# A change to a kernel

A Trainium2 kernel in raw Bass. Each change is traced through the code before it is run; then its result is given, and at the end why.

## The inputs

From the reference program:

~~~python
kernel_name = 'mk_cond_resid_d1_seqx_r2_bba3f0'
_drawn_inputs = setup_inputs
def setup_inputs(seed: int=0):
    np.random.seed(seed)
    _w = jnp.asarray
    def _rec_inputs():
        import jax
        import jax.numpy as jnp
        _rk = jax.random.key(seed)
        x = -0.000125 + 0.9999 * jax.random.normal(jax.random.fold_in(_rk, 1), (16, 512, 512), jnp.float32)
        _lenS = 512 - jax.random.randint(jax.random.fold_in(_rk, 7), (16,), 0, max(1, 512 // 4) + 1, jnp.int32)
        _lenS2 = 512 - jax.random.randint(jax.random.fold_in(_rk, 8), (16,), 0, max(1, 512 // 4) + 1, jnp.int32)
        cond_1024 = -0.00493535 + 1.00056 * jax.random.normal(jax.random.fold_in(_rk, 11), (16, 512), jnp.float32)
        return (x, cond_1024)
    x, cond_1024 = _rec_inputs()
    def _L0_cond_setup():
        import jax, jax.numpy as jnp
        import numpy as np
        import math
        N, T, D, H = (64, 256, 512, 512)
        key = jax.random.key(seed)
        k1, k2, k3, k4 = jax.random.split(key, 4)
        x = jax.random.normal(k1, (N, T, D), dtype=jnp.float32)
        h0 = jax.random.normal(k2, (N, H), dtype=jnp.float32)
        Wx = jax.random.normal(k3, (D, 4 * H), dtype=jnp.float32) / math.sqrt(D)
        Wh = jax.random.normal(k4, (H, 4 * H), dtype=jnp.float32) / math.sqrt(H)
        b = jnp.zeros((4 * H,), dtype=jnp.float32)
        return {'x': x, 'h0': h0, 'Wx': Wx, 'Wh': Wh, 'b': b}
    _L0_cond_all = _L0_cond_setup()
    _L0_cond_in = {k: v for k, v in _L0_cond_all.items() if k in ('Wx', 'Wh', 'b')}
    del _L0_cond_all
    return {'x': x, 'cond_1024': cond_1024, 'L0_cond_Wx': _L0_cond_in['Wx'], 'L0_cond_Wh': _L0_cond_in['Wh'], 'L0_cond_b': _L0_cond_in['b']}
def setup_inputs(seed=0):
    import zlib
    import numpy as np
    out = dict(_drawn_inputs(seed))
    spreads = {'L0_cond_b': (0.0, 0.1)}
    factors = {}
    for name, (base, spread) in spreads.items():
        noise = np.random.default_rng([zlib.crc32(name.encode()), seed]).standard_normal(out[name].shape)
        drawn = base * np.exp(spread * noise) if base else spread * noise
        out[name] = jnp.asarray(drawn.astype(out[name].dtype))
    for name, factor in factors.items():
        out[name] = (out[name] * factor).astype(out[name].dtype)
    return out
~~~

## The kernel

This version passes the check below. Lines that stand in the diff are not repeated here, as marked.

~~~python
from contextlib import ExitStack
import concourse.bass as bass
from concourse import mybir
ALU = mybir.AluOpType
ACT = mybir.ActivationFunctionType
AX = mybir.AxisListType
F32 = mybir.dt.float32
F16 = mybir.dt.float16
I32 = mybir.dt.int32
TINY = 2.0 ** -60
# ... lines 11 to 27 stand in the diff
        def psum(name, shape, dt):
            return ctx.enter_context(nc.psum_tensor(name, shape, dt))
        def sem(name):
            return ctx.enter_context(nc.semaphore(name))
        w32 = {k: sb(f"{k}32", [128, C, NG * Q, GL], F32) for k in ("wx", "wh")}
        w_high = {k: sb(f"{k}_high", [128, C, NG * Q, GL], F16) for k in ("wx", "wh")}
        w_low = {k: sb(f"{k}_low", [128, C, NG * Q, GL], F16) for k in ("wx", "wh")}
        b_rows = sb("b_rows", [33, NG * Q, GL], F32)
        b_high = sb("b_high", [33, NG * Q, GL], F16)
        b_halves = sb("b_halves", [128, NG * Q, GL], F16)
        b_sel = sb("b_sel", [128, 32], F32)
        b_ones = [sb(f"b_ones{i}", [128, 32], F16) for i in range(2)]
        h0_feat = sb("h0_feat", [128, C, B], F32)
        ones = sb("ones", [128, 128], F32)
        w_tops = sb("w_tops", [128, 2, C], F32)
        tops = sb("tops", [128, 4], F32)
        bounds = sb("bounds", [128, 4], F32)
        exponents = sb("exponents", [128, 4], I32)
        scale_bits = sb("scale_bits", [128, 4], I32)
        inverse_bits = sb("inverse_bits", [128, 4], I32)
        wx_scale, wh_scale, b_full_scale, h0_scale = (scale_bits[:, n:n + 1].bitcast(F32) for n in range(4))
        wx_inverse, wh_inverse = (inverse_bits[:, n:n + 1].bitcast(F32) for n in range(2))
        half_scale = sb("half_scale", [128, 3], F32)
        top_scale = sb("top_scale", [128, 1], F32)
        b_cap = sb("b_cap", [128, 1], F32)
        h0_cap = sb("h0_cap", [128, 1], F32)
        b_scale = sb("b_scale", [128, 1], F32)
        factors = sb("factors", [128, 5], F32)
        x_tops = sb("x_tops", [128, 4], F32)
        x_top = sb("x_top", [128, 1], F32)
        x_bound = sb("x_bound", [128, 1], F32)
        x_exponent = sb("x_exponent", [128, 1], I32)
        x_scale_bits = sb("x_scale_bits", [128, 1], I32)
        acc_scale = sb("acc_scale", [128, 1], F32)
# ... lines 62 to 71 stand in the diff
        gates = [[sb(f"gates{p}{n}", [128, 5, 2 * B], F32) for n in range(NG)] for p in range(2)]
        products = [sb(f"products{n}", [128, 2, 2 * B], F32) for n in range(NG)]
        o_gate = [sb(f"o_gate{n}", [128, 2 * B], F32) for n in range(NG)]
        cell_tanh = [sb(f"cell_tanh{n}", [128, 2 * B], F32) for n in range(NG)]
        acc = [[psum(f"acc{p}{n}", [128, 512], F32) for n in range(NG)] for p in range(2)]
        sums = psum("sums", [128, 512], F32)
        w_loaded = {k: [sem(f"{k}_loaded{c}") for c in range(C)] for k in ("wx", "wh")}
        b_loaded = sem("b_loaded")
        h0_loaded = sem("h0_loaded")
        x_loaded = [sem(f"x_loaded{i}") for i in range(2)]
        out_free = [sem(f"out_free{i}") for i in range(2)]
        ones_ready = sem("ones_ready")
        zeroed = sem("zeroed")
        dve_setup = sem("dve_setup")
        tops_ready = sem("tops_ready")
        sums_ready = sem("sums_ready")
        wx_scale_ready = sem("wx_scale_ready")
        wh_scale_ready = sem("wh_scale_ready")
        wx_high_done = sem("wx_high_done")
        wh_high_done = sem("wh_high_done")
# ... lines 92 to 103 stand in the diff
        preact_ready = sem("preact_ready")
        gates_ready = sem("gates_ready")
# ... lines 106 to 111 stand in the diff
        block = ctx.enter_context(nc.Block())
        @block.sync
        def _(sp):
            sp.dma_start(x_ring[0][:], x[:, 0:CHUNK, :]).then_inc(x_loaded[0], 16)
# ... lines 116 to 133 stand in the diff
            pool.wait_ge(zeroed, 1)
# ... lines 135 to 177 stand in the diff
            act.dma_start(b_rows[32:33], bias).then_inc(b_loaded, 16)
            act.dma_start(h0_feat[:], h0).then_inc(h0_loaded, 16)
            for c in range(C):
                act.dma_start(w32["wh"][:, c], wh[:, c]).then_inc(w_loaded["wh"][c], 16)
            def high_of_w(k, n, c, done):
                act.activation(w_high[k][:, c, :, 0:64], w32[k][:, c, :, 0:64], ACT.Copy, scale=scale_bits[:, n:n + 1].bitcast(F32))
                act.activation(w_high[k][:, c, :, 64:GL], w32[k][:, c, :, 64:GL], ACT.Copy, scale=half_scale[:, n:n + 1])\
                    .then_inc(done, 1)
            act.wait_ge(wx_scale_ready, 1)
            for c in range(C):
                high_of_w("wx", 0, c, wx_high_done)
# ... lines 189 to 211 stand in the diff
            pe.wait_ge(x_top_ready, 1)
            pe.matmul(sums[:, 8:9], ones[:], x_top[:], start=True, stop=True).then_inc(x_sum_ready, 1)
            pe.wait_ge(tops_ready, 1)
            pe.matmul(sums[:, 0:1], ones[:], tops[:, 0:1], start=True, stop=True).then_inc(sums_ready, 1)
            pe.wait_ge(tops_ready, 2)
            pe.matmul(sums[:, 1:4], ones[:], tops[:, 1:4], start=True, stop=True).then_inc(sums_ready, 1)
            def input_part(slot, chunk, par, n):
                for c in range(C):
                    for w in (w_high["wx"], w_low["wx"]):
                        for j in range(Q):
                            pe.matmul(acc[par][n][32 * j:32 * j + 32, 0:GL], x_halves[:, slot, c], w[:, c, n * Q + j],
                                      start=(c == 0 and w is w_high["wx"]), stop=False, skip_group_check=True)
# ... lines 224 to 259 stand in the diff
            def then(ins):
                count[0] += 1
                ins.then_inc(dve_setup, 1)
                dve.wait_ge(dve_setup, count[0])
            def search_w(k, n, c):
                dve.wait_ge(w_loaded[k][c], 16)
                dve.tensor_reduce(w_tops[:, n, c:c + 1], w32[k][:, c], AX.XY, ALU.max, apply_absolute_value=True)\
                    .then_inc(dve_setup, 1)
                count[0] += 1
            def scale_of(a, b):
                then(dve.tensor_scalar(bounds[:, a:b], sums[:, a:b], TINY, None, ALU.max))
                then(dve.tensor_scalar(exponents[:, a:b], bounds[:, a:b].bitcast(I32), 0x7F800000, None, ALU.bitwise_and))
                dve.tensor_scalar(scale_bits[:, a:b], exponents[:, a:b], -1.0, float((127 + 14 + 127) << 23), ALU.mult, ALU.add)
                then(dve.tensor_scalar(inverse_bits[:, a:b], exponents[:, a:b], float(-(14 << 23)), None, ALU.add))
            def low_of_w(k, n, c, high_done, done):
                dve.wait_ge(high_done, c + 1)
                dve.scalar_tensor_tensor(w_low[k][:, c, :, 0:64], w32[k][:, c, :, 0:64], scale_bits[:, n:n + 1].bitcast(F32),
                                         w_high[k][:, c, :, 0:64], ALU.mult, ALU.subtract)
                dve.scalar_tensor_tensor(w_low[k][:, c, :, 64:GL], w32[k][:, c, :, 64:GL], half_scale[:, n:n + 1],
# ... lines 279 to 285 stand in the diff
            then(dve.tensor_reduce(tops[:, 3:4], h0_feat[:], AX.XY, ALU.max, apply_absolute_value=True))
            for c in range(C):
                search_w("wx", 0, c)
            dve.wait_ge(dve_setup, count[0])
            dve.tensor_reduce(tops[:, 0:1], w_tops[:, 0], AX.X, ALU.max).then_inc(tops_ready, 1)
            search_w("wh", 1, 0)
            dve.wait_ge(sums_ready, 1)
            scale_of(0, 1)
            dve.tensor_scalar(half_scale[:, 0:1], wx_scale, 0.5, None, ALU.mult).then_inc(wx_scale_ready, 1)
            dve.wait_ge(wx_scale_ready, 1)
            for c in range(1, C):
                search_w("wh", 1, c)
                low_of_w("wx", 0, c - 1, wx_high_done, wx_low_done)
            dve.wait_ge(dve_setup, count[0])
            dve.tensor_reduce(tops[:, 1:2], w_tops[:, 1], AX.X, ALU.max).then_inc(tops_ready, 1)
            low_of_w("wx", 0, C - 1, wx_high_done, wx_low_done)
            dve.wait_ge(sums_ready, 2)
            scale_of(1, 4)
            dve.tensor_scalar(half_scale[:, 1:2], wh_scale, 0.5, None, ALU.mult).then_inc(wh_scale_ready, 1)
            then(dve.tensor_scalar(b_cap[:], b_full_scale, 2.0 ** 14, None, ALU.mult))
            then(dve.tensor_scalar(top_scale[:], wh_scale, 2.0 ** 13, b_cap[:], ALU.mult, ALU.min))
            then(dve.tensor_scalar(b_scale[:], b_full_scale, top_scale[:], None, ALU.min))
            dve.tensor_scalar(half_scale[:, 2:3], b_scale[:], 0.5, None, ALU.mult)
            dve.tensor_scalar(h0_cap[:], wh_scale, h0_scale, None, ALU.mult)
            dve.tensor_copy(factors[:, 0:1], wx_inverse)
            dve.tensor_scalar(factors[:, 1:2], wh_inverse, 0.5, None, ALU.mult)
            dve.tensor_copy(factors[:, 2:3], wh_inverse)
            dve.tensor_scalar(factors[:, 3:4].bitcast(I32), b_scale[:].bitcast(I32), -1.0, float(254 << 23), ALU.mult, ALU.add)
            then(dve.memset(factors[:, 4:5], 1.0))
            def x_bound_of():
                dve.tensor_scalar(x_bound[:], sums[:, 8:9], TINY, None, ALU.max).then_inc(scale_step, 1)
            def x_exponent_of():
                dve.tensor_scalar(x_exponent[:], x_bound[:].bitcast(I32), 0x7F800000, None, ALU.bitwise_and).then_inc(scale_step, 1)
            def x_scale_of():
                dve.tensor_scalar(x_scale_bits[:], x_exponent[:], -1.0, float((127 + 14 + 127) << 23), ALU.mult, ALU.add)\
                    .then_inc(scale_step, 1)
            def acc_scale_of():
                dve.tensor_scalar(acc_scale[:], x_scale_bits[:].bitcast(F32), wx_scale, top_scale[:], ALU.mult, ALU.min)\
                    .then_inc(scale_step, 1)
            def scales_of(par):
                dve.tensor_scalar(scales[par][:], factors[:], acc_scale[:], None, ALU.mult).then_inc(scale_step, 1)
            def inverses_of(par):
                dve.tensor_scalar(inverses[par][:], scales[par][:].bitcast(I32), -1.0, float(254 << 23), ALU.mult, ALU.add)\
                    .then_inc(x_scale_ready, 1)
            dve.wait_ge(x_sum_ready, 1)
            x_bound_of()
            dve.wait_ge(scale_step, 1)
            x_exponent_of()
            dve.wait_ge(scale_step, 2)
            x_scale_of()
            dve.wait_ge(scale_step, 3)
            acc_scale_of()
            dve.wait_ge(scale_step, 4)
            then(dve.tensor_scalar(acc_scale[:], acc_scale[:], h0_cap[:], None, ALU.min))
            scales_of(0)
# ... lines 341 to 349 stand in the diff
                                       None, ALU.mult))
            dve.tensor_copy(b_halves[0:1], b_high[0:1]).then_inc(b_ready, 1)
            dve.scalar_tensor_tensor(b_halves[32:33, :, 0:64], b_rows[32:33, :, 0:64], b_scale[32:33],
# ... lines 353 to 438 stand in the diff
    from concourse.bass_utils import run_bass_kernel_spmd
    nc = bacc.Bacc("TRN2", target_bir_lowering=False, num_devices=1)
    x = np.asarray(inputs["x"])
    T = x.shape[1]
    def features_first(a):
        return a.reshape(B, -1, Q, C, 32).transpose(2, 4, 1, 3, 0).reshape(128, -1, C * B)
    def weight_tiles(w):
# ... lines 446 to 452 stand in the diff
        "b": np.asarray(inputs["L0_cond_b"]).reshape(G, Q, NG, 2, 32)[list(GATE_ORDER)].transpose(2, 1, 0, 3, 4).reshape(1, NG * Q, 256),
    }
    arrays, args = {}, []
    for name, a in laid.items():
        a = np.ascontiguousarray(a)
        arrays[f"in_{name}"] = a
        args.append(nc.dram_tensor(f"in_{name}", a.shape, mybir.dt.from_np(a.dtype), kind="ExternalInput").ap())
    args.append(nc.dram_tensor("out_0", (128, T, C * B), F32, kind="ExternalOutput").ap())
    lstm_kernel(nc, *args)
    r = run_bass_kernel_spmd(nc, [arrays], core_ids=[0])
    y = np.asarray(r.results[0]["out_0"])
    return np.ascontiguousarray(y.reshape(Q, 32, T, C, B).transpose(4, 2, 0, 3, 1).reshape(B, T, Q * C * 32))
~~~

## The check

Each version is built for the chip and then run in the instruction-level simulator with its race detector on. The run must end, and the outputs must be finite and agree with the reference within bounds. A version can fail by a data race, a semaphore race, a deadlock, NaN or inf, wrong values, a read of memory that it has not written, or a refusal by the build. The simulator fills memory that was never written with NaN and refuses most reads of bytes that still belong to an earlier tile. The race detector takes semaphore waits and drains, with what follows from them, as order. Queue order serves between TensorE's matmuls and transposes, except in the row-tile case below; on another engine it does not order a compute instruction's write after an earlier compute instruction's read, whatever the distance. It also counts as data races, when nothing orders them, two engines on one PSUM bank and 32-partition quadrant, reads included; two matmuls from different row tiles of one tiling mode into one bank and quadrant; and two Pool instructions in which different Q7 cores both read or both write the same 16 partitions, the cores being counted from each operand's start partition. A wait on an engine's compute instruction covers its earlier compute instructions. Most reads of SBUF or PSUM bytes last written under another tensor's name are refused, padding included.

## Change 1, to the kernel above

~~~diff
--- before.py
+++ after.py
@@ -11,17 +11,16 @@
 G, Q, C, B = 4, 4, 4, 16
 NG = 2
 CHUNK = 16
-PARTS = ((0, 1), (2, 3))
+QUARTER = 4
+QUARTERS = CHUNK // QUARTER
 GATE_ORDER = (3, 1, 0, 2)
 def lstm_kernel(nc, x, h0, wx, wh, bias, out):
     P, T = out.shape[0], out.shape[1]
     F = C * B
     CHUNKS = T // CHUNK
-    TURNS = CHUNKS // 2
-    STEPS = 2 * CHUNK
     HALF = CHUNK // 2
     GL = 256
-    assert P == 128 and T % STEPS == 0 and x.shape[1] == T + STEPS
+    assert P == 128 and T % CHUNK == 0 and CHUNKS >= 2 and x.shape[1] == T
     with ExitStack() as ctx:
         def sb(name, shape, dt):
             return ctx.enter_context(nc.sbuf_tensor(name, shape, dt))
@@ -62,10 +61,9 @@
         scales = [sb(f"scales{i}", [128, 5], F32) for i in range(2)]
         inverses = [sb(f"inverses{i}", [128, 5], I32) for i in range(2)]
         x_ring = [sb(f"x_ring{i}", [128, CHUNK, F], F32) for i in range(2)]
-        x_scaled = sb("x_scaled", [128, 4, F], F32)
         x_halves = sb("x_halves", [128, CHUNK, C, 2, B], F16)
         out_ring = [sb(f"out_ring{i}", [128, HALF, F], F32) for i in range(2)]
-        h_halves = [sb(f"h_halves{i}", [128, C, 2, B], F16) for i in range(2)]
+        h_halves = [sb(f"h_halves{i}", [128, C, 3, B], F16) for i in range(2)]
         h_feat = [sb(f"h_feat{i}", [128, C, B], F32) for i in range(2)]
         turned = [sb(f"turned{n}", [128, 8, 2, B], F32) for n in range(NG)]
         preact = [sb(f"preact{n}", [128, 8, B], F32) for n in range(NG)]
@@ -92,12 +90,12 @@
         wx_low_done = sem("wx_low_done")
         wh_low_done = sem("wh_low_done")
         b_ready = sem("b_ready")
+        x_tops_done = sem("x_tops_done")
         x_top_ready = sem("x_top_ready")
         x_sum_ready = sem("x_sum_ready")
         x_scale_ready = sem("x_scale_ready")
         scale_step = sem("scale_step")
-        x_high_done = sem("x_high_done")
-        x_scaled_done = sem("x_scaled_done")
+        x_high_ready = sem("x_high_ready")
         x_ready = sem("x_ready")
         acc_ready = sem("acc_ready")
         turned_ready = sem("turned_ready")
@@ -106,6 +104,7 @@
         products_ready = sem("products_ready")
         cell_ready = sem("cell_ready")
         cell_tanh_ready = sem("cell_tanh_ready")
+        h_high_ready = sem("h_high_ready")
         h_feat_ready = sem("h_feat_ready")
         h_ready = sem("h_ready")
         out_ready = sem("out_ready")
@@ -116,18 +115,16 @@
             for c in range(C):
                 sp.dma_start(w32["wx"][:, c], wx[:, c]).then_inc(w_loaded["wx"][c], 16)
             sp.dma_start(x_ring[1][:], x[:, CHUNK:2 * CHUNK, :]).then_inc(x_loaded[1], 16)
-            with sp.Fori(0, TURNS) as i:
-                for par in range(2):
-                    for half in range(2):
-                        sp.wait_ge(out_ready, i * STEPS + (par * CHUNK + (half + 1) * HALF))
-                        sp.dma_start(out[:, bass.ds(i * STEPS + (par * CHUNK + half * HALF), HALF), :], out_ring[half][:])\
-                            .then_inc(out_free[half], 16)
-                    sp.dma_start(x_ring[par][:], x[:, bass.ds(i * STEPS + (par * CHUNK + STEPS), CHUNK), :])\
-                        .then_inc(x_loaded[par], 16)
+            for chunk in range(CHUNKS):
+                for half in range(2):
+                    first = chunk * CHUNK + half * HALF
+                    sp.wait_ge(out_ready, first + HALF)
+                    sp.dma_start(out[:, first:first + HALF, :], out_ring[half][:]).then_inc(out_free[half], 16)
+                if chunk + 2 < CHUNKS:
+                    first = (chunk + 2) * CHUNK
+                    sp.dma_start(x_ring[chunk % 2][:], x[:, first:first + CHUNK, :]).then_inc(x_loaded[chunk % 2], 16)
             for half in range(2):
                 sp.wait_ge(out_free[half], 16 * CHUNKS + 1)
-            for par in range(2):
-                sp.wait_ge(x_loaded[par], 16 * (TURNS + 1))
         @block.gpsimd
         def _(pool):
             pool.memset(b_sel[:], 0.0).then_inc(zeroed, 1)
@@ -135,43 +132,15 @@
             pool.memset(b_sel[0:1, 0:B], 1.0).then_inc(zeroed, 1)
             pool.wait_ge(zeroed, 2)
             pool.memset(b_sel[32:33, 0:B], 1.0).then_inc(zeroed, 1)
-            pool.wait_ge(zeroed, 3)
             pool.memset(ones[:], 1.0).then_inc(ones_ready, 1)
             pool.memset(b_halves[:], 0.0).then_inc(zeroed, 1)
             pool.memset(tops[:], 0.0).then_inc(zeroed, 1)
             for p in range(2):
+                pool.memset(h_halves[p][:], 0.0).then_inc(zeroed, 1)
                 for n in range(NG):
                     pool.memset(gates[p][n][:], 0.0).then_inc(zeroed, 1)
             for half in range(2):
                 pool.memset(out_ring[half][:], 0.0).then_inc(out_free[half], 1)
-            pool.wait_ge(zeroed, 9)
-            def halves_of_x(par, q, nth, ready):
-                source = x_ring[par][:, 4 * q:4 * q + 4, :].rearrange("p t (c b) -> p (t c) b", b=B)
-                target = x_halves[:, 4 * q:4 * q + 4].rearrange("p t c s b -> p (t c) s b")
-                scaled = x_scaled[:].rearrange("p t (c b) -> p (t c) b", b=B)
-                pool.tensor_scalar(target[:, :, 0, :], source, scales[par][:, 0:1], None, ALU.mult).then_inc(x_high_done, 1)
-                pool.wait_ge(x_ready, ready)
-                pool.tensor_scalar(scaled, source, scales[par][:, 0:1], None, ALU.mult).then_inc(x_scaled_done, 1)
-                pool.wait_ge(x_high_done, nth)
-                pool.wait_ge(x_scaled_done, nth)
-                pool.tensor_tensor(target[:, :, 1, :], scaled, target[:, :, 0, :], ALU.subtract).then_inc(x_ready, 1)
-            def bias_scale(par):
-                pool.tensor_scalar(b_ones[par][:], b_sel[:], scales[par][:, 3:4], None, ALU.mult).then_inc(x_ready, 1)
-            pool.wait_ge(x_loaded[0], 16)
-            pool.wait_ge(x_scale_ready, 1)
-            bias_scale(0)
-            for q in range(4):
-                halves_of_x(0, q, q + 1, q + 1)
-            with pool.Fori(0, TURNS) as i:
-                for k in range(2):
-                    par = 1 - k
-                    pool.wait_ge(x_loaded[par], (i + 1) * 16 + 16 * k)
-                    pool.wait_ge(x_scale_ready, i * 2 + (k + 2))
-                    for q in range(4):
-                        pool.wait_ge(acc_ready, i * NG * STEPS + NG * (k * CHUNK + 4 * q + 4))
-                        if q == 0:
-                            bias_scale(par)
-                        halves_of_x(par, q, i * 8 + (4 * k + q + 5), i * 10 + (5 * k + q + 6))
         @block.scalar
         def _(act):
             act.dma_start(b_rows[0:1], bias).then_inc(b_loaded, 16)
@@ -189,23 +158,36 @@
             act.wait_ge(wh_scale_ready, 1)
             for c in range(C):
                 high_of_w("wh", 1, c, wh_high_done)
+            def high_of_x(chunk, q):
+                steps = slice(QUARTER * q, QUARTER * q + QUARTER)
+                act.activation(x_halves[:, steps, :, 0, :], x_ring[chunk % 2][:, steps, :].rearrange("p t (c b) -> p t c b", b=B),
+                               ACT.Copy, scale=scales[chunk % 2][:, 0:1]).then_inc(x_high_ready, 1)
             rescale = [act.alloc_register(f"rescale{p}") for p in range(2)]
+            act.wait_ge(x_loaded[0], 16)
             act.wait_ge(x_scale_ready, 1)
+            high_of_x(0, 0)
+            high_of_x(0, 1)
             act.reg_load(rescale[0], inverses[0][0:1, 4:5])
-            with act.Fori(0, TURNS) as i:
-                for s in range(STEPS):
-                    par = s % 2
-                    chunk = s // CHUNK
-                    for n in range(NG):
-                        act.wait_ge(preact_ready, i * NG * STEPS + (NG * s + n + 1))
-                        act.activation(gates[par][n][:, 1:5, :], preact[n][:].rearrange("p (g c) b -> p g (c b)", g=G), ACT.Tanh,
-                                       scale=rescale[chunk]).then_inc(gates_ready, 1)
-                        act.wait_ge(cell_ready, i * NG * STEPS + (NG * s + n + 1))
-                        act.activation(cell_tanh[n][:], gates[1 - par][n][:, 0, :], ACT.Tanh, scale=0.5)\
-                            .then_inc(cell_tanh_ready, 1)
-                    if s % CHUNK == CHUNK - 2:
-                        act.wait_ge(x_scale_ready, i * 2 + (chunk + 2))
-                        act.reg_load(rescale[1 - chunk], inverses[1 - chunk][0:1, 4:5])
+            for t in range(T):
+                par = t % 2
+                chunk, at = divmod(t, CHUNK)
+                for n in range(NG):
+                    act.wait_ge(preact_ready, NG * t + n + 1)
+                    act.activation(gates[par][n][:, 1:5, :], preact[n][:].rearrange("p (g c) b -> p g (c b)", g=G), ACT.Tanh,
+                                   scale=rescale[chunk % 2]).then_inc(gates_ready, 1)
+                for n in range(NG):
+                    act.wait_ge(cell_ready, NG * t + n + 1)
+                    act.activation(cell_tanh[n][:], gates[1 - par][n][:, 0, :], ACT.Tanh, scale=0.5)\
+                        .then_inc(cell_tanh_ready, 1)
+                if at in (0, 1):
+                    high_of_x(chunk, at + 2)
+                if at in (13, 14) and chunk + 1 < CHUNKS:
+                    if at == 13:
+                        act.wait_ge(x_loaded[(chunk + 1) % 2], 16 * ((chunk + 1) // 2 + 1))
+                        act.wait_ge(x_scale_ready, chunk + 2)
+                    high_of_x(chunk + 1, at - 13)
+                    if at == 14:
+                        act.reg_load(rescale[(chunk + 1) % 2], inverses[(chunk + 1) % 2][0:1, 4:5])
         @block.tensor
         def _(pe):
             pe.wait_ge(ones_ready, 1)
@@ -224,36 +206,46 @@
                 for j in range(Q):
                     pe.matmul(acc[par][n][32 * j:32 * j + 32, 0:GL], b_ones[chunk][:], b_halves[:, n * Q + j],
                               start=False, stop=False, skip_group_check=True)
-            def recurrent_part(par, n, of):
+            def recurrent_low(par, n, of):
                 for c in of:
-                    for w in (w_high["wh"], w_low["wh"]):
-                        for j in range(Q):
-                            last = pe.matmul(acc[par][n][32 * j:32 * j + 32, 0:GL], h_halves[1 - par][:, c], w[:, c, n * Q + j],
-                                             start=False, stop=(c == C - 1 and w is w_low["wh"]), skip_group_check=True)
+                    for j in range(Q):
+                        pe.matmul(acc[par][n][32 * j:32 * j + 32, 0:GL], h_halves[1 - par][:, c, 0:2], w_low["wh"][:, c, n * Q + j],
+                                  start=False, stop=False, skip_group_check=True)
+            def recurrent_high(par, n, of):
+                for c in of:
+                    for j in range(Q):
+                        last = pe.matmul(acc[par][n][32 * j:32 * j + 32, 0:GL], h_halves[1 - par][:, c, 1:3], w_high["wh"][:, c, n * Q + j],
+                                         start=False, stop=c == C - 1, skip_group_check=True)
                 return last
             pe.wait_ge(wx_low_done, C)
             pe.wait_ge(b_ready, 2)
-            pe.wait_ge(x_ready, 2)
+            pe.wait_ge(x_ready, 1)
             for n in range(NG):
                 input_part(0, 0, 0, n)
             pe.wait_ge(wh_low_done, C)
-            with pe.Fori(0, TURNS) as i:
-                for s in range(STEPS):
-                    par = s % 2
-                    pe.wait_ge(h_ready, i * NG * STEPS + (NG * s + 1))
+            for t in range(T):
+                par = t % 2
+                chunk, at = divmod(t, CHUNK)
+                pe.wait_ge(h_high_ready, NG * t + 1)
+                recurrent_low(par, 0, (0, 1))
+                recurrent_low(par, 1, (0, 1))
+                pe.wait_ge(h_ready, NG * t + 1)
+                recurrent_high(par, 0, (0, 1))
+                pe.wait_ge(h_high_ready, NG * t + 2)
+                recurrent_low(par, 0, (2, 3))
+                pe.wait_ge(h_ready, NG * t + 2)
+                recurrent_high(par, 0, (2, 3)).then_inc(acc_ready, 1)
+                recurrent_high(par, 1, (0, 1))
+                recurrent_low(par, 1, (2, 3))
+                recurrent_high(par, 1, (2, 3)).then_inc(acc_ready, 1)
+                if at == 9 and chunk + 1 < CHUNKS:
+                    pe.wait_ge(x_top_ready, chunk + 2)
+                    pe.matmul(sums[:, 8:9], ones[:], x_top[:], start=True, stop=True).then_inc(x_sum_ready, 1)
+                if t + 1 < T:
+                    if (t + 1) % QUARTER == 0:
+                        pe.wait_ge(x_ready, (t + 1) // QUARTER + 1)
                     for n in range(NG):
-                        recurrent_part(par, n, PARTS[0])
-                    pe.wait_ge(h_ready, i * NG * STEPS + (NG * s + 2))
-                    for n in range(NG):
-                        recurrent_part(par, n, PARTS[1]).then_inc(acc_ready, 1)
-                    if s % CHUNK == 9:
-                        pe.wait_ge(x_top_ready, i * 2 + (s // CHUNK + 2))
-                        pe.matmul(sums[:, 8:9], ones[:], x_top[:], start=True, stop=True).then_inc(x_sum_ready, 1)
-                    following = s + 1
-                    if following % 4 == 0:
-                        pe.wait_ge(x_ready, i * 10 + (5 * (following // CHUNK) + following // 4 % 4 + 2))
-                    for n in range(NG):
-                        input_part(following % CHUNK, following // CHUNK % 2, 1 - par, n)
+                        input_part((t + 1) % CHUNK, (t + 1) // CHUNK % 2, 1 - par, n)
         @block.vector
         def _(dve):
             count = [0]
@@ -279,7 +271,7 @@
                                          w_high[k][:, c, :, 64:GL], ALU.mult, ALU.subtract).then_inc(done, 1)
             dve.wait_ge(x_loaded[0], 16)
             dve.tensor_reduce(x_top[:], x_ring[0][:], AX.XY, ALU.max, apply_absolute_value=True).then_inc(x_top_ready, 1)
-            dve.wait_ge(zeroed, 9)
+            dve.wait_ge(zeroed, 11)
             dve.wait_ge(b_loaded, 32)
             then(dve.tensor_reduce(tops[0:1, 2:3], b_rows[0:1], AX.XY, ALU.max, apply_absolute_value=True))
             dve.wait_ge(h0_loaded, 16)
@@ -341,9 +333,11 @@
             dve.wait_ge(scale_step, 5)
             inverses_of(0)
             dve.wait_ge(x_scale_ready, 1)
-            then(dve.tensor_scalar(h_halves[1][:, :, 0, :], h0_feat[:], scales[0][:, 2:3], None, ALU.mult))
-            dve.scalar_tensor_tensor(h_halves[1][:, :, 1, :], h0_feat[:], scales[0][:, 2:3], h_halves[1][:, :, 0, :],
+            dve.tensor_scalar(h_halves[1][:, :, 1, :], h0_feat[:], scales[0][:, 2:3], None, ALU.mult).then_inc(h_high_ready, NG)
+            dve.wait_ge(h_high_ready, NG)
+            dve.scalar_tensor_tensor(h_halves[1][:, :, 2, :], h0_feat[:], scales[0][:, 2:3], h_halves[1][:, :, 1, :],
                                      ALU.mult, ALU.subtract).then_inc(h_ready, NG)
+            dve.tensor_scalar(b_ones[0][:], b_sel[:], scales[0][:, 3:4], None, ALU.mult)
             for row in (0, 32):
                 dve.tensor_scalar(b_high[row:row + 1, :, 0:64], b_rows[row:row + 1, :, 0:64], b_scale[row:row + 1], None, ALU.mult)
                 then(dve.tensor_scalar(b_high[row:row + 1, :, 64:GL], b_rows[row:row + 1, :, 64:GL], half_scale[row:row + 1, 2:3],
@@ -353,86 +347,104 @@
                                      b_high[32:33, :, 0:64], ALU.mult, ALU.subtract)
             dve.scalar_tensor_tensor(b_halves[32:33, :, 64:GL], b_rows[32:33, :, 64:GL], half_scale[32:33, 2:3],
                                      b_high[32:33, :, 64:GL], ALU.mult, ALU.subtract).then_inc(b_ready, 1)
+            def low_of_x(chunk, q):
+                steps = slice(QUARTER * q, QUARTER * q + QUARTER)
+                halves = x_halves[:, steps].rearrange("p t c s b -> p (t c) s b")
+                dve.wait_ge(x_high_ready, QUARTERS * chunk + q + 1)
+                dve.scalar_tensor_tensor(halves[:, :, 1, :], x_ring[chunk % 2][:, steps, :].rearrange("p t (c b) -> p (t c) b", b=B),
+                                         scales[chunk % 2][:, 0:1], halves[:, :, 0, :], ALU.mult, ALU.subtract).then_inc(x_ready, 1)
+            low_of_x(0, 0)
+            low_of_x(0, 1)
             for c in range(C):
                 low_of_w("wh", 1, c, wh_high_done, wh_low_done)
-            with dve.Fori(0, TURNS) as i:
-                for s in range(STEPS):
-                    par = s % 2
-                    chunk, at = divmod(s, CHUNK)
-                    following = (s + 1) // CHUNK % 2
-                    nth = [i * NG * STEPS + (NG * s + n + 1) for n in range(NG)]
-                    def turn(n):
-                        dve.wait_ge(acc_ready, nth[n])
-                        dve.transpose(turned[n][:].rearrange("p g s b -> p (g s b)"), acc[par][n][:, 0:GL]).then_inc(turned_ready, 1)
-                    def add_halves(n):
-                        dve.wait_ge(turned_ready, nth[n])
-                        dve.tensor_tensor(preact[n][:], turned[n][:, :, 0, :], turned[n][:, :, 1, :], ALU.add).then_inc(preact_ready, 1)
-                    def gate_products(n):
-                        dve.wait_ge(gates_ready, nth[n])
-                        dve.scalar_tensor_tensor(products[n][:], gates[par][n][:, 2:4, :], 1.0, gates[par][n][:, 0:2, :],
-                                                 ALU.add, ALU.mult).then_inc(products_ready, 1)
-                    def output_gate(n):
-                        dve.tensor_scalar(o_gate[n][:], gates[par][n][:, 4, :], 1.0, scales[following][:, 1:2], ALU.add, ALU.mult)
-                    def new_cell(n):
-                        dve.wait_ge(products_ready, nth[n])
-                        dve.scalar_tensor_tensor(gates[1 - par][n][:, 0, :], products[n][:, 0, :], 0.5, products[n][:, 1, :],
-                                                 ALU.mult, ALU.add).then_inc(cell_ready, 1)
-                    def new_h(n):
-                        cs = slice(2 * n, 2 * n + 2)
-                        og, ct = (t[n][:].rearrange("p (c b) -> p c b", b=B) for t in (o_gate, cell_tanh))
-                        dve.wait_ge(cell_tanh_ready, nth[n])
-                        dve.tensor_tensor(h_halves[par][:, cs, 0, :], og, ct, ALU.mult)
-                        dve.tensor_tensor(h_feat[par][:, cs, :], og, ct, ALU.mult).then_inc(h_feat_ready, 1)
-                    def low_of_h(n):
-                        cs = slice(2 * n, 2 * n + 2)
-                        dve.wait_ge(h_feat_ready, nth[n])
-                        dve.tensor_tensor(h_halves[par][:, cs, 1, :], h_feat[par][:, cs, :], h_halves[par][:, cs, 0, :], ALU.subtract)\
-                            .then_inc(h_ready, 1)
-                    turn(0)
-                    add_halves(0)
-                    turn(1)
-                    gate_products(0)
-                    output_gate(0)
-                    new_cell(0)
-                    add_halves(1)
-                    new_h(0)
-                    low_of_h(0)
-                    gate_products(1)
-                    output_gate(1)
-                    new_cell(1)
-                    k = i * 10 + (5 * chunk + 5)
-                    if at in (3, 4, 5, 6):
-                        if at == 3:
-                            dve.wait_ge(x_loaded[1 - chunk], i * 16 + 16 * (chunk + 1))
-                        q = at - 3
-                        dve.tensor_reduce(x_tops[:, q:q + 1], x_ring[1 - chunk][:, 4 * q:4 * q + 4, :], AX.XY, ALU.max,
-                                          apply_absolute_value=True)
-                    elif at == 8:
-                        dve.tensor_reduce(x_top[:], x_tops[:], AX.X, ALU.max).then_inc(x_top_ready, 1)
-                    elif at == 10:
-                        dve.wait_ge(x_sum_ready, i * 2 + (chunk + 2))
-                        x_bound_of()
-                    elif at == 11:
-                        dve.wait_ge(scale_step, k + 1)
-                        x_exponent_of()
-                        dve.wait_ge(scale_step, k + 2)
-                        x_scale_of()
-                    elif at == 12:
-                        dve.wait_ge(scale_step, k + 3)
-                        acc_scale_of()
-                        dve.wait_ge(scale_step, k + 4)
-                        scales_of(1 - chunk)
-                    elif at == 13:
-                        dve.wait_ge(scale_step, k + 5)
-                        inverses_of(1 - chunk)
-                    new_h(1)
-                    low_of_h(1)
-                    half, slot = divmod(at, HALF)
-                    if slot == 0:
-                        dve.wait_ge(out_free[half], i * 32 + (16 * chunk + 1))
-                    dve.scalar_tensor_tensor(out_ring[half][:, slot, :], h_feat[par][:].rearrange("p c b -> p (c b)"),
-                                             inverses[following][:, 2:3].bitcast(F32), x_ring[chunk][:, at, :],
-                                             ALU.mult, ALU.add).then_inc(out_ready, 1)
+            for t in range(T):
+                par = t % 2
+                chunk, at = divmod(t, CHUNK)
+                later = (chunk + 1) % 2
+                following = (t + 1) // CHUNK % 2
+                nth = [NG * t + n + 1 for n in range(NG)]
+                def turn(n):
+                    dve.wait_ge(acc_ready, nth[n])
+                    dve.transpose(turned[n][:].rearrange("p g s b -> p (g s b)"), acc[par][n][:, 0:GL]).then_inc(turned_ready, 1)
+                def add_halves(n):
+                    dve.wait_ge(turned_ready, nth[n])
+                    dve.tensor_tensor(preact[n][:], turned[n][:, :, 0, :], turned[n][:, :, 1, :], ALU.add).then_inc(preact_ready, 1)
+                def gate_products(n):
+                    dve.wait_ge(gates_ready, nth[n])
+                    dve.scalar_tensor_tensor(products[n][:], gates[par][n][:, 2:4, :], 1.0, gates[par][n][:, 0:2, :],
+                                             ALU.add, ALU.mult).then_inc(products_ready, 1)
+                def output_gate(n):
+                    dve.tensor_scalar(o_gate[n][:], gates[par][n][:, 4, :], 1.0, scales[following][:, 1:2], ALU.add, ALU.mult)
+                def new_cell(n):
+                    dve.wait_ge(products_ready, nth[n])
+                    dve.scalar_tensor_tensor(gates[1 - par][n][:, 0, :], products[n][:, 0, :], 0.5, products[n][:, 1, :],
+                                             ALU.mult, ALU.add).then_inc(cell_ready, 1)
+                def high_of_h(n):
+                    og, ct = (k[n][:].rearrange("p (c b) -> p c b", b=B) for k in (o_gate, cell_tanh))
+                    dve.wait_ge(cell_tanh_ready, nth[n])
+                    dve.tensor_tensor(h_halves[par][:, 2 * n:2 * n + 2, 1, :], og, ct, ALU.mult).then_inc(h_high_ready, 1)
+                def full_h(n):
+                    og, ct = (k[n][:].rearrange("p (c b) -> p c b", b=B) for k in (o_gate, cell_tanh))
+                    dve.tensor_tensor(h_feat[par][:, 2 * n:2 * n + 2, :], og, ct, ALU.mult).then_inc(h_feat_ready, 1)
+                def low_of_h(n):
+                    cs = slice(2 * n, 2 * n + 2)
+                    dve.wait_ge(h_feat_ready, nth[n])
+                    dve.tensor_tensor(h_halves[par][:, cs, 2, :], h_feat[par][:, cs, :], h_halves[par][:, cs, 1, :], ALU.subtract)\
+                        .then_inc(h_ready, 1)
+                turn(0)
+                add_halves(0)
+                turn(1)
+                add_halves(1)
+                gate_products(0)
+                output_gate(0)
+                new_cell(0)
+                gate_products(1)
+                output_gate(1)
+                high_of_h(0)
+                new_cell(1)
+                full_h(0)
+                low_of_h(0)
+                high_of_h(1)
+                full_h(1)
+                low_of_h(1)
+                half, slot = divmod(at, HALF)
+                if slot == 0:
+                    dve.wait_ge(out_free[half], 16 * chunk + 1)
+                dve.scalar_tensor_tensor(out_ring[half][:, slot, :], h_feat[par][:].rearrange("p c b -> p (c b)"),
+                                         inverses[following][:, 2:3].bitcast(F32), x_ring[chunk % 2][:, at, :],
+                                         ALU.mult, ALU.add).then_inc(out_ready, 1)
+                if at in (1, 2):
+                    low_of_x(chunk, at + 1)
+                if chunk + 1 == CHUNKS:
+                    continue
+                if at in (3, 4, 5, 6):
+                    if at == 3:
+                        dve.wait_ge(x_loaded[later], 16 * ((chunk + 1) // 2 + 1))
+                    q = at - 3
+                    dve.tensor_reduce(x_tops[:, q:q + 1], x_ring[later][:, QUARTER * q:QUARTER * q + QUARTER, :], AX.XY, ALU.max,
+                                      apply_absolute_value=True).then_inc(x_tops_done, 1)
+                elif at == 8:
+                    dve.wait_ge(x_tops_done, QUARTERS * (chunk + 1))
+                    dve.tensor_reduce(x_top[:], x_tops[:], AX.X, ALU.max).then_inc(x_top_ready, 1)
+                elif at == 10:
+                    dve.wait_ge(x_sum_ready, chunk + 2)
+                    x_bound_of()
+                elif at == 11:
+                    dve.wait_ge(scale_step, 5 * chunk + 6)
+                    x_exponent_of()
+                    dve.wait_ge(scale_step, 5 * chunk + 7)
+                    x_scale_of()
+                elif at == 12:
+                    dve.wait_ge(scale_step, 5 * chunk + 8)
+                    acc_scale_of()
+                    dve.wait_ge(scale_step, 5 * chunk + 9)
+                    scales_of(later)
+                elif at == 13:
+                    dve.wait_ge(scale_step, 5 * chunk + 10)
+                    inverses_of(later)
+                    dve.tensor_scalar(b_ones[later][:], b_sel[:], scales[later][:, 3:4], None, ALU.mult)
+                elif at in (14, 15):
+                    low_of_x(chunk + 1, at - 14)
 def kernel(**inputs):
     import numpy as np
     from concourse import bacc
@@ -446,7 +458,7 @@
         w = w.reshape(Q, C, 32, G, Q, NG, 2, 32)[:, :, :, GATE_ORDER]
         return w.transpose(0, 2, 1, 5, 4, 3, 6, 7).reshape(128, C, NG * Q, 256)
     laid = {
-        "x": np.pad(features_first(x), ((0, 0), (0, 2 * CHUNK), (0, 0))),
+        "x": features_first(x),
         "h0": features_first(np.asarray(inputs["cond_1024"])[:, None]).reshape(128, C, B),
         "wx": weight_tiles(np.asarray(inputs["L0_cond_Wx"])),
         "wh": weight_tiles(np.asarray(inputs["L0_cond_Wh"])),
~~~

### Trace

1. Hunks in order.
- Constants: `QUARTER=4`; `TURNS`, `STEPS` go; x is unpadded.
- Buffers: `x_scaled` goes; `h_halves` becomes [128,4,3,16].
- Semaphores: `x_tops_done`, `x_high_ready`, `h_high_ready` are new.
- SP: loop unrolled over 32 chunks.
- Pool: `wait_ge(zeroed, 3)` removed; `h_halves` memsets added; `halves_of_x`, `bias_scale` and their waits removed.
- ACT: `high_of_x` writes `x_halves[..., 0, :]`; tanh order changed.
- PE: `recurrent_low`, `recurrent_high`; new waits.
- DVE setup: `zeroed` 11; `h_halves[1]` slots 1, 2; `b_ones[0]`; `low_of_x`.
- DVE loop: unrolled, reordered, writes `b_ones[later]`.
- Host: padding removed.

2. Pool neighbours. Is anything lost with `wait_ge(zeroed, 3)`? The memset of `b_sel[32:33, 0:B]` is now followed at once by `memset(ones[:])`. Counting cores from each operand's start partition, the first is core 0 writing partition 32. In the second, core 2 writes partitions 32-47. The check's rule names two Pool instructions in which different cores both write the same 16 partitions, and it makes no condition on shared bytes. The later memsets of `b_halves`, `tops`, `h_halves`, `gates` and `out_ring` have the same shape, and no Pool wait follows. The other `b_sel` neighbours keep their waits: full memset, wait 1, row 0, wait 2, row 32. Wait 2 is not explained by this same rule, since rows 0 and 32 share no group. The removed wait 3 protected no shared bytes, as `ones` and `b_sel` are different tensors, so this rule is the only hazard it closes. The Trainium skill (GPSIMD Engine Reference) states that consecutive Pool instructions are no barrier between Q7 cores. This pair is unordered on every schedule, in the first instructions of the run.

3. Count of `zeroed`. Three `b_sel` memsets, `b_halves`, `tops`: 5. Then 2×(1+2)=6, total 11. `dve.wait_ge(zeroed, 11)` is the final value, and it precedes DVE's writes of `tops`, `h_halves[1]`, `b_halves` and its read of `b_sel`. That closes.

4. Space. `h_halves` grows by 128 bytes each and `x_scaled` frees 1 KiB, so the total falls. The loops become 512 unrolled steps: PE issues about 136 matmuls per step; the Trainium skill does not say whether a program-size limit applies. The largest semaphore value is about 1026, as in the looped version.

5. SP. The reload of `x_ring[chunk % 2]` follows `out_ready >= chunk*16+16`, a DVE instruction at at=15, which covers DVE's earlier reads, including `low_of_x(chunk, 3)` at at=2. That instruction waited on `x_high_ready >= 4*chunk+4`, which covers ACT's reads. `low_of_x(chunk+1, 1)` after it reads the other ring. Load counts: chunk 1 needs 16·1, chunk 2 needs 32 on ring 0, chunk 31 needs 16·16 on ring 1; these match `16*((chunk+1)//2+1)`. `out_free` ends at 1+16·32=513, as waited.

6. ACT high write against PE's read of `x_halves`. `high_of_x(chunk+1, 0)` at at=13 overwrites slots 0-3, read by `input_part` in steps up to at=2. ACT waited on `preact_ready` of step 13, which follows `acc_ready` of step 13, a later matmul. Quarter 1 at at=14: slots 4-7 were read by at=6. Quarter 2 at at=0: slots 8-11 of the previous chunk, long read. Quarter 3 at at=1: slot 15 was read in the previous at=14. All covered. Order of increments: (0,0),(0,1),(0,2),(0,3),(1,0),(1,1): number 4·chunk+q+1 holds.

7. `x_ready`. PE at t=3 waits for 2, t=7 for 3, t=11 for 4, t=15 for 5, which is `low_of_x(1,0)` at DVE at=14. That needs ACT's at=13 write, which needs `x_scale_ready >= 2` from DVE at=13. ACT's wait stands after step 13's cell tanh, which is all DVE step 13 needs, so no cycle forms. t=19 waits for 6, given at at=15. Last: t=507 waits for 128, given at chunk 31 at=2.

8. `b_ones[later]` is written at at=13 before `low_of_x(chunk+1,0)`, whose `x_ready` PE waits on at t=15; the wait covers it. `b_ones[0]` precedes `b_ready`. Its read of `scales[later]` follows `scale_step >= 5*chunk+10`. Counts: setup gives 5, each chunk 5 more: 6 to 10 for chunk 0. The previous reader of `b_ones[later]` finished a chunk earlier, behind `acc_ready`.

9. Arithmetic of the three slots. `[c, 0:2]` is (0, high) against `w_low`; `[c, 1:3]` is (high, low) against `w_high`. Rows sum in `add_halves` to high·w_high + low·w_high + high·w_low; only low·w_low, about 2^-22 relative, is dropped. Both slices are 32 contiguous fp16 columns. Slot 0 is zeroed by Pool and reaches PE through DVE's `zeroed` wait and `h_high_ready`.

10. h semaphores. Setup gives 2 each, so t=0 waits 1 and 2 pass. Step 0 gives 3 and 4, for t=1's waits 3 and 4. `recurrent_low` on c 0,1 reads slots 0,1 while DVE writes slot 2: disjoint bytes. `low_of_h(n)` waits on `h_feat_ready`, later than `high_of_h(n)`. Overwriting `h_halves[par]` in step t follows `turn(1)`'s `acc_ready` 2t+2, later than step t-1's matmuls. One point stays open: waits of 1 against a single increment of 2 at t=0 are met by one increment only, and the old `h_ready` had that form; no second candidate exists.

11. PSUM. `input_part` of t+1 writes `acc[1-par]`, last read by `turn` in step t-1, which precedes `h_high_ready` 2t+1. `turn(0)` reads `acc[par][0]` while PE writes `acc[par][1]`, another bank. `sums` at at=9 follows `x_top_ready`, later than the previous `x_bound_of`.

12. Same-engine reuse on DVE. `o_gate[0]` write in step t: `gates_ready` chain passes through `preact_ready`, a later DVE instruction than the old read. `x_tops` rewrite and `scales[later]` rewrite sit behind many such waits; ACT's last read of `scales[later]` is covered by `x_high_ready`. `output_gate(n)` to `high_of_h(n)`: `cell_tanh_ready` follows `cell_ready` from `new_cell(n)`, issued after it; `high_of_h(0)` before `new_cell(1)` needs only cell 0. In the last chunk `following` is 0, stale but written scales, applied and inverted consistently. `reg_load` of `rescale[(chunk+1)%2]` at at=14 touches the register not in use this chunk.

13. Weighing. The loop's counts, values and PSUM use close. The one finding is step 2: the row-32 memset and the following full-partition Pool memsets lose their only wait. It holds on every schedule and comes at the start. The doubt is whether the detector applies the rule across different tensors; as the check is worded, it does. The forecast is a data race on Pool.

Verdict before the run: it fails with a data race (chance of passing: 27 in 100).

### Result

The version failed with a data race.

~~~text
RaceCondition: Serialization hazard (Pool instruction with Q7 core 0 writing SBUF partitions 32-47 then Pool instruction with Q7 core 2 writing SBUF partitions 32-47): the earlier instruction is Pool instruction #7 and engine Pool is only synchronized with Pool instructions through #6 when the current instruction issues; two Q7 cores both reading, or both writing, the same 16 SBUF partitions at the same time can corrupt data and hang the Pool engine (seen on trn2 hardware). Make the Pool engine wait for the earlier instruction's completion before it issues the current one.
Earlier instruction:
I-224 :  PL Memset wait:S[zeroed]>=2 out=[dt.float32@b_sel_set+1024:[[32, 1], [1, 16]]] mode=Const constant=1065353216  update:S[zeroed]++1
Current instruction:
I-225 :  PL Memset out=[dt.float32@ones_set:[[128, 128], [1, 128]]] mode=Const constant=1065353216  update:S[ones_ready]++1
~~~

## Trying a fix

Step 2 of the trace found this fault. I-224, instruction #7, is its row-32 memset of `b_sel`, with core 0 on partitions 32-47; I-225 is the memset of `ones`, with core 2 there. Pool is synchronized only through #6, so the deleted wait for 3 has to return.

~~~diff
--- before.py
+++ after.py
@@ -133,4 +133,5 @@
             pool.wait_ge(zeroed, 2)
             pool.memset(b_sel[32:33, 0:B], 1.0).then_inc(zeroed, 1)
+            pool.wait_ge(zeroed, 3)
             pool.memset(ones[:], 1.0).then_inc(ones_ready, 1)
             pool.memset(b_halves[:], 0.0).then_inc(zeroed, 1)
~~~

The third `zeroed` increment belongs to the row-32 memset, so the wait puts its completion before `ones`. All later Pool memsets start at partition 0, where each core keeps its own partitions. Counts and space stay: `zeroed` still ends at 11. A second fault may have been hidden, chiefly the PE reads of `h_halves` slots 0 and 1 beside DVE writes of slot 2, though those bytes are disjoint. The loop's other chains close, so a pass is favoured. Chance of passing: 83 in 100.

The patched version passed the check.

The run confirms that the one wait, back before the memset of `ones`, cures the fault; the patched version was not run on a chip. It gives up one line of the change and the overlap of two setup memsets. The printed Pool code shows no other place to mend. The `h_halves` reads beside writes of slot 2, the risk that the forecast named, raised no message.

## Why change 1 failed

The check's rule on Pool instructions decides the case: cores are counted from each operand's start partition, and shared bytes are not asked for. Before the change, `pool.wait_ge(zeroed, 3)` protected the pair, because that count is reached only when the row-32 memset completes.

The message reports corruption and hangs seen on trn2, so a chip is at risk; the version was not run on one.

The trace in hindsight. The forecast was right, and step 2 decided it. The doubt in step 13, whether the rule applies across different tensors, is settled: it does. One detail of step 12 is false: `following` is `(t + 1) // CHUNK % 2`, which is 1 through the last chunk and 0 only in its last step, t=511; the step's conclusion that scale and inverse stay consistent still holds. The trace named no second fault, and none showed. The patched version differs from the failing one by the one wait, so the open points, the program size in step 4 and the waits of 1 against an increment of 2 in step 10, did not stop the check.

To carry over. When a wait between two Pool instructions is removed, compare the start partitions of the operands that both read, or both write, even if the tensors differ: a write that starts at partition 32 followed by a full-height write puts different cores on the same 16 partitions.
